# A change to a kernel

A Trainium2 kernel in raw Bass. Each change is traced through the code before it is run; then its result is given, and at the end why.

## The kernel

This version passes the check below. Parts that the changes do not touch are left out, as marked.

~~~python
from contextlib import ExitStack
import concourse.bass as bass
from concourse import mybir
F32 = mybir.dt.float32
F32R = mybir.dt.float32r
ALU = mybir.AluOpType
ACT = mybir.ActivationFunctionType
P = 128
RMS_EPS = 1e-6
LN_EPS = 1e-5
def resnorm_kernel(nc, x, x_t, adj, wq, bq, wk, bk, wv, bv, wo, bo, w1, b1, w2, b2,
                   alpha1, gamma1, alpha2, gamma2, out):
    B, N, D = x.shape
    F = w1.shape[1]
    H = 8
    DH = D // H
    NPAIR = H // 2
    PW = 64 + DH
    KT = D // P
    FT = F // P
    BPB = 2
    TB = BPB * N
    NT = TB // P
    QT = N // P
    NBLK = B // BPB
    STEPS = H * BPB
    T_LAG, C_LAG = 3, 4
    LAST = STEPS + C_LAG
    TAIL = 14
    SLOTS = T_LAG + 1
    SCALE = float(DH) ** -0.5
    QK0, VP, QKP = 2, NT, 2 * (NPAIR - 1)
    PROJ = QK0 + VP + QKP
    PARTS = (3, 3, 1, 2, 1, 2, 1, 2, 1, 2, 1, 1, 1, 1, 1, 1)
    assert sum(PARTS) == NPAIR * 2 * KT
    assert N == 256 and D == 384 and B % BPB == 0 and PROJ % 2 == 0
    xf = x.rearrange("b n d -> (b n) d")
    outf = out.rearrange("b n d -> (b n) d")
    adj_v = adj.rearrange("b (t p) k -> p (b t) k", p=P)
    with ExitStack() as ctx:
        cursor = [nc.sbuf_base + (-nc.sbuf_base) % 64]
        def put(name, shape, dt=F32, at=None):
            size = 4
            for n in shape[1:]:
# ... lines 45 to 49 left out
        def sem(name):
            return ctx.enter_context(nc.semaphore(name))
# ... lines 52 to 59 left out
        nbq, bkc, bvc = put("nbq", [P, NPAIR]), put("bkc", [P, NPAIR]), put("bvc", [P, NPAIR])
# ... lines 61 to 91 left out
        EARLY = 3
        LATE = 2 * D
# ... lines 94 to 97 left out
        psum = ctx.enter_context(nc.psum_tensor("psum", [P, 8, 512], F32))
        PROJ_BANK, SCORE_BANK, PT_BANK, CTX_BANK = (0, 1), (2, 3), (4, 5), (6, 7)
        WO_BANK = (2, 3, 4, 5)
        X1T_BANK = (6, 7, 2)
        F1_BANK = (3, 2)
        F2_BANK = (4, 5, 6, 7)
        WO_CHUNKS, W1_CHUNKS, W2_CHUNKS = NPAIR // 2, KT * (F // LATE), FT // 2
        NCHUNK = EARLY + WO_CHUNKS + W1_CHUNKS + W2_CHUNKS
        w_in = [sem(f"w_in{n}") for n in range(NCHUNK)]
        const_in = sem("const_in")
        xt_in = [sem(f"xt_in{k}") for k in range(KT)]
        adj_in = sem("adj_in")
        x_in = [sem(f"x_in{t}") for t in range(NT)]
        xg_in = [sem(f"xg_in{t}") for t in range(2)]
        out_dma = [sem(f"out_dma{t}") for t in range(NT)]
        dve_past, pool_past = sem("dve_past"), sem("pool_past")
        zero_done = sem("zero_done")
        const_done = sem("const_done")
        ident_done = sem("ident_done")
        first_hi, first_lo = [sem(f"first_hi{k}") for k in range(KT)], [sem(f"first_lo{k}") for k in range(KT)]
        wh_done = sem("wh_done")
        wl_done = sem("wl_done")
        proj_done = sem("proj_done")
        sc_done = sem("sc_done")
        pt_done = sem("pt_done")
        av_done = sem("av_done")
        wo_done = sem("wo_done")
        x1t_done = sem("x1t_done")
        f1_done = sem("f1_done")
# ... lines 127 to 138 left out
        proj_l = sem("proj_l")
# ... lines 140 to 165 left out
        rstd_done = sem("rstd_done")
        def since(eng, semaphore, count):
            if not (isinstance(count, int) and count <= 0):
                eng.wait_ge(semaphore, count)
        def parts_at(s):
            if s >= STEPS:
                return []
            n = sum(PARTS[:s])
            return [(1 + m // (2 * KT), m // KT % 2, m % KT) for m in range(n, n + PARTS[s])]
        def projected_before(s):
            return [(p, which) for p, which, k in parts_at(s - 1) if k == KT - 1] if s > 0 else []
        chunks = [("wq", 0), ("wk", 0), ("wv", 0)] + [("wo", n) for n in range(WO_CHUNKS)] \
            + [("w1", n) for n in range(W1_CHUNKS)] + [("w2", n) for n in range(W2_CHUNKS)]
        WO_WHOLE = EARLY + WO_CHUNKS
        W1_WHOLE = [WO_WHOLE + (k + 1) * (F // LATE) for k in range(KT)]
        W2_WHOLE = [W1_WHOLE[-1] + n + 1 for n in range(W2_CHUNKS)]
        def stage_of(c):
            return stage[c if c < EARLY else EARLY + (c - EARLY) % 2]
        def chunk_at(s):
            c = EARLY + s - 1
            return c if s >= 1 and c < NCHUNK else None
        def chunk_parts(c):
            name, n = chunks[c]
            s = stage_of(c)
            if name in ("wq", "wk"):
                h, l = (wq_h, wq_l) if name == "wq" else (wk_h, wk_l)
                parts = []
                for a in range(2):
                    src = s[:, 0:KT * D].rearrange("p (r a d) -> p r a d", a=2, d=DH)[:, :, a, :]
                    dst = [w[:, :, :].rearrange("p k (r c) -> p (k r) c", r=NPAIR)[:, :, 64 * a:64 * a + DH]
                           for w in (h, l)]
                    parts.append((src, *dst))
                return parts
            if name == "wv":
                return [(s[:, 0:KT * D].rearrange("p (k n) -> p k n", k=KT), wv_h[:, :, :], wv_l[:, :, :])]
            if name == "wo":
                v = s[:, :].rearrange("p (r n) -> p r n", r=2)
                return [(v[0:PW], wo_h[0:PW, 2 * n:2 * n + 2, :], wo_l[0:PW, 2 * n:2 * n + 2, :])]
            if name == "w1":
                k, m = divmod(n * LATE, F)
                return [(s[:, :], w1_h[:, k, m:m + LATE], w1_l[:, k, m:m + LATE])]
            v = s[:, :].rearrange("p (g n) -> p g n", g=2)
            return [(v, w2_h[:, 2 * n:2 * n + 2, :], w2_l[:, 2 * n:2 * n + 2, :])]
        pair_biases = [(bq, nbq), (bk, bkc), (bv, bvc)]
        NCONST = 2 * len(pair_biases) + 2 + 6
        block = ctx.enter_context(nc.Block())
        @block.sync
        def _(sp):
            def load_chunk(c):
                name, n = chunks[c]
                s = stage_of(c)
                if c >= EARLY + 2:
                    sp.wait_ge(wl_done, c - 1)
                if name in ("wq", "wk", "wv"):
                    w = {"wq": wq, "wk": wk, "wv": wv}[name]
                    sp.dma_start(s[:, 0:KT * D].rearrange("p (k n) -> p k n", k=KT),
                                 w.rearrange("(k p) n -> p k n", p=P)).then_inc(w_in[c], 16)
                elif name == "wo":
                    v = s[:, :].rearrange("p (r n) -> p r n", r=2)
                    src = wo.rearrange("(r a d) n -> a d r n", r=NPAIR, a=2)
                    for a in range(2):
                        sp.dma_start(v[64 * a:64 * a + DH], src[a, :, 2 * n:2 * n + 2, :]).then_inc(w_in[c], 16)
                elif name == "w1":
                    k, m = divmod(n * LATE, F)
                    sp.dma_start(s[:, :], w1[k * P:(k + 1) * P, m:m + LATE]).then_inc(w_in[c], 16)
                else:
                    sp.dma_start(s[:, :].rearrange("p (g n) -> p g n", g=2),
                                 w2[2 * n * P:2 * (n + 1) * P, :].rearrange("(g p) n -> p g n", p=P)
                                 ).then_inc(w_in[c], 16)
            def load_xt(i, odd, k):
                sp.dma_start(xt_raw[odd][:, k, :], x_t[k * P:(k + 1) * P, bass.ds(i * TB, TB)])\
                    .then_inc(xt_in[k], 16)
            def load_adj(i):
                sp.dma_start(nadj[:, :, :], adj_v[:, bass.ds(i * NT, NT), :]).then_inc(adj_in, 16)
            def load_x(dst, i, t, arrived):
                sp.dma_start(dst, xf[bass.ds(i * TB + t * P, P), :]).then_inc(arrived, 16)
            def loads_and_stores(i, odd, tail=True, more=True):
                if more:
                    sp.wait_ge(proj_done, i * PROJ if tail else QK0)
                    for k in range(KT):
                        if tail:
                            sp.wait_ge(xt_done, (i - 1) * KT + k + 1)
                        load_xt(i + 1, 1 - odd, k)
                if tail:
                    j = i - 1
                    for t in range(2):
                        sp.wait_ge(w_done, j * NT + t + 1)
                        load_x(xg[:, t, :], j, t + 2, xg_in[t])
                    for t in range(NT):
                        sp.wait_ge(out_done, j * NT + t + 1)
                        sp.dma_start(outf[bass.ds(j * TB + t * P, P), :], x1[:, t, :]).then_inc(out_dma[t], 16)
                else:
                    for c in range(EARLY, NCHUNK):
                        load_chunk(c)
                    sp.wait_ge(wl_done, NCHUNK)
                for t in range(NT):
                    since(sp, out_dma[t], i * 16)
                    load_x(x1[:, t, :], i, t, x_in[t])
                if more:
                    sp.wait_ge(max_done, i * (STEPS * QT) + STEPS * QT)
                    load_adj(i + 1)
                for t in range(2):
                    since(sp, w_done, i * NT - NT + t + 3)
                    load_x(xg[:, t, :], i, t, xg_in[t])
            for k in range(KT):
                load_xt(0, 0, k)
                if k == 0:
                    load_chunk(0)
            load_chunk(1)
            load_chunk(2)
            sp.wait_ge(zero_done, 1)
            for dram, tile in pair_biases:
                src = dram.rearrange("(r a d) -> a d r", r=NPAIR, a=2)
                for a in range(2):
                    sp.dma_start(tile[64 * a:64 * a + DH, :], src[a], allow_slow_non_contiguous=True).then_inc(const_in, 16)
            sp.dma_start(g1c[:, :], gamma1.rearrange("(k p) -> p k", p=P), allow_slow_non_contiguous=True).then_inc(const_in, 16)
            sp.dma_start(hb1[:, :], b1.rearrange("(f p) -> p f", p=P), allow_slow_non_contiguous=True).then_inc(const_in, 16)
            for tile, dram in ((bo_bc, bo), (gb2_bc, gamma1), (a1_bc, alpha1), (a2_bc, alpha2),
                               (g2_bc, gamma2), (junk, b2)):
                sp.dma_start(tile[:, :], dram.partition_broadcast(P)).then_inc(const_in, 16)
            load_adj(0)
            loads_and_stores(0, 0, tail=False)
# ... lines 288 to 292 left out
            for t in range(2):
                sp.wait_ge(w_done, j * NT + t + 1)
                load_x(xg[:, t, :], j, t + 2, xg_in[t])
            for t in range(NT):
                sp.wait_ge(out_done, j * NT + t + 1)
                sp.dma_start(outf[j * TB + t * P:j * TB + (t + 1) * P, :], x1[:, t, :]).then_inc(out_dma[t], 16)
            for t in range(NT):
                sp.wait_ge(out_dma[t], 16 * NBLK)
        @block.gpsimd
        def _(pool):
            def split_xt(i, odd, k):
                pool.wait_ge(xt_in[k], i * 16 + 16)
                pool.sem_inc(pool_past, 1)
                raw, high, low = xt_raw[odd][:, k, :], xt_h[odd][:, k, :], xt_l[odd][:, k, :]
                pool.tensor_scalar(high, raw, 1.0, 0.0, ALU.mult, ALU.add).then_inc(xt_hi, 1)
                pool.wait_ge(xt_hi, (i - 1) * KT + k + 1)
                pool.tensor_tensor(low, raw, high.bitcast(F32), ALU.subtract).then_inc(xt_done, 1)
            def first_split(k):
                pool.wait_ge(xt_in[k], 16)
                pool.tensor_scalar(xt_h[0][:, k, :], xt_raw[0][:, k, :], 1.0, 0.0, ALU.mult, ALU.add)\
                    .then_inc(first_hi[k], 1)
                pool.wait_ge(first_hi[k], 1)
                pool.tensor_tensor(xt_l[0][:, k, :], xt_raw[0][:, k, :], xt_h[0][:, k, :].bitcast(F32), ALU.subtract)\
                    .then_inc(first_lo[k], 1)
            def negate_adj(i):
                pool.wait_ge(adj_in, i * 16 + 16)
                pool.sem_inc(pool_past, 1)
                pool.tensor_scalar(nadj[:, :, :], nadj[:, :, :], -1.0, 0.0, ALU.mult, ALU.add).then_inc(nadj_done, 1)
            def normalise(i, s):
                pool.wait_ge(rec_done, i * STEPS + s + 1)
                pool.sem_inc(pool_past, 1)
                for q in range(QT):
                    c = s * QT + q
                    last = pool.tensor_scalar(prob[:, s % SLOTS, q * N:(q + 1) * N], prob[:, s % SLOTS, q * N:(q + 1) * N],
                                              rrec[:, c:c + 1], 0.0, ALU.mult, ALU.add)
                last.then_inc(prob_done, 1)
            def add_bo(i, t):
                pool.wait_ge(x_in[t], i * 16 + 16)
                pool.tensor_tensor(x1[:, t, :], x1[:, t, :], bo_bc[:, :], ALU.add).then_inc(x_done, 1)
            def add_xg(j, t):
                pool.wait_ge(xg_in[t % 2], j * 32 + 16 * (t // 2) + 16)
                pool.tensor_tensor(xg[:, t % 2, :], xg[:, t % 2, :], g2_bc[:, :], ALU.add).then_inc(xg_done, 1)
            def rsqrt_mean(sums, mean, root, t, eps, mean_done, root_done, count):
                pool.sem_inc(pool_past, 1)
# ... lines 337 to 340 left out
            def norm1_root(i, t):
                pool.wait_ge(sq1_done, i * NT + t + 1)
                rsqrt_mean(ss1, ms1, r1, t, RMS_EPS, ms1_done, r1_done, i * NT + t + 1)
            def add_b2(i, t):
                pool.wait_ge(x1t_done, i * KT + KT)
                pool.tensor_tensor(x1[:, t, :], x1[:, t, :], gb2_bc[:, :], ALU.add).then_inc(x1b_done, 1)
            def norm2_root(j, t):
                pool.wait_ge(sq2_done, j * NT + t + 1)
                rsqrt_mean(ss2, ms2, r2, t, RMS_EPS, ms2_done, r2_done, j * NT + t + 1)
            def layer_mean(j, t):
                pool.wait_ge(w_done, j * NT + t + 1)
                pool.sem_inc(pool_past, 1)
                pool.tensor_scalar(nmean[:, t:t + 1], sw[:, t:t + 1], -1.0 / D, 0.0, ALU.mult, ALU.add)\
                    .then_inc(nmean_done, 1)
            def layer_root(j, t):
                pool.wait_ge(var_done, j * NT + t + 1)
                rsqrt_mean(sv, msv, rstd, t, LN_EPS, msv_done, rstd_done, j * NT + t + 1)
            def tail_step(j, s):
                if s == 0:
                    for t in range(NT):
                        norm2_root(j, t)
                for t in range(NT):
                    if s == (2, 3, 6, 7)[t]:
                        layer_mean(j, t)
                    if s == (5, 6, 9, 10)[t]:
                        layer_root(j, t)
                if s in (4, 5):
                    add_xg(j, s - 2)
            def work(i, odd, tail=True, more=True):
                for s in range(STEPS):
                    if tail:
                        tail_step(i - 1, s)
                    normalise(i, s)
                    if more and s in (5, 7, 8):
                        split_xt(i + 1, 1 - odd, (5, 7, 8).index(s))
                for t in range(NT):
                    add_bo(i, t)
                for t in range(NT):
                    norm1_root(i, t)
                for t in range(NT):
                    add_b2(i, t)
                if more:
                    negate_adj(i + 1)
                for t in range(2):
                    add_xg(i, t)
            pool.memset(mhalf[:, :], -0.5)
            pool.memset(ident[:, :], 0.0).then_inc(ident_done, 1)
            pool.wait_ge(ident_done, 1)
            pool.affine_select(out=ident[:, :], in_=ident[:, :], compare_op=ALU.not_equal, fill=1.0, base=0,
                               pattern=[[-1, P]], channel_multiplier=1).then_inc(ident_done, 1)
            first_split(0)
            first_split(2)
            pool.wait_ge(const_in, 16 * NCONST)
            pool.tensor_scalar(nbq[:, :], nbq[:, :], -SCALE, 0.0, ALU.mult, ALU.add)
            pool.tensor_scalar(hb1[:, :], hb1[:, :], 0.5, 0.0, ALU.mult, ALU.add)
            pool.tensor_tensor(gb2_bc[:, :], gb2_bc[:, :], junk[:, :], ALU.add).then_inc(const_done, 1)
            negate_adj(0)
            work(0, 0, tail=False)
            with pool.Fori(1, NBLK - 2, 2) as i:
                work(i, 1)
                work(i + 1, 0)
            work(NBLK - 1, 1, more=False)
            for s in range(TAIL):
                tail_step(NBLK - 1, s)
        @block.scalar
        def _(act):
            def weights_high(c):
                act.wait_ge(w_in[c], 32 if chunks[c][0] == "wo" else 16)
                for staged, high, _ in chunk_parts(c):
                    last = act.activation(high, staged, ACT.Copy, scale=-SCALE if c == 0 else 1.0)
                last.then_inc(wh_done, 1)
            def proj_high(n, bank, dst, bias=None):
                act.wait_ge(proj_done, n + 1)
                src = psum[0:dst.shape[0], bank, 0:dst.shape[1]]
                if bias is None:
                    act.activation(dst, src, ACT.Copy).then_inc(proj_h, 1)
                else:
                    act.activation(dst, src, ACT.Identity, bias=bias).then_inc(proj_h, 1)
            def qk_high(i, p, which):
                n = i * PROJ + (which if p == 0 else QK0 + VP + 2 * (p - 1) + which)
                since(act, sc_done, i * STEPS + 4 * (p - 1))
                proj_high(n, PROJ_BANK[which], (qh, kh)[which][p % 2][0:PW, :], (nbq, bkc)[which][0:PW, p:p + 1])
            def v_high(i, t):
                since(act, av_done, i * STEPS)
                proj_high(i * PROJ + QK0 + t, PROJ_BANK[t % 2], v_h[:, t, :])
            def exponentials(i, s):
                for q in range(QT):
                    c = s * QT + q
                    act.wait_ge(max_done, i * (STEPS * QT) + c + 1)
                    part = prob[:, s % SLOTS, q * N:(q + 1) * N]
                    act.activation(part, part, ACT.Exp, bias=nmax[:, c:c + 1], scale=-1.0,
                                   accum_out=rsum[:, c:c + 1]).then_inc(exp_done, 1)
            def pt_high(i, s):
                act.wait_ge(pt_done, i * STEPS + s + 1)
                since(act, av_done, i * STEPS + s - 1)
                act.activation(pt_h[:, s % 2, :], psum[:, PT_BANK[s % 2], :], ACT.Copy).then_inc(pt_hi, 1)
# ... lines 437 to 442 left out
            def square1(i, t):
                act.wait_ge(t1_done, i * NT + t + 1)
                act.activation(psum[:, WO_BANK[t], 0:D], x1[:, t, :], ACT.Square,
                               accum_out=ss1[:, t:t + 1]).then_inc(sq1_done, 1)
            def x1t_high(i, k):
                act.wait_ge(x1t_done, i * KT + k + 1)
                act.activation(x1t_h[:, k, :], psum[:, X1T_BANK[k], :], ACT.Identity,
                               bias=g1c[:, k:k + 1]).then_inc(x1t_hi, 1)
# ... lines 451 to 458 left out
            def hidden_high(i, f):
                act.wait_ge(g_done, i * FT + f + 1)
                if f >= 4:
                    act.wait_ge(f2_step, i * 8 + f - 3)
                act.activation(g_h[:, f % 4, :], sil[:, f % 2, :], ACT.Copy).then_inc(g_hi, 1)
            def square2(j, t):
                act.wait_ge(z_done, j * NT + t + 1)
                act.activation(psum[:, F2_BANK[t], 0:D], x1[:, t, :], ACT.Square,
                               accum_out=ss2[:, t:t + 1]).then_inc(sq2_done, 1)
            def variance(j, t):
                act.wait_ge(nmean_done, j * NT + t + 1)
                since(act, var_done, j * NT + t)
                act.activation(junk[:, :], x1[:, t, :], ACT.Square, bias=nmean[:, t:t + 1],
                               accum_out=sv[:, t:t + 1]).then_inc(var_done, 1)
            def tail_step(j, s):
                if s == 0:
                    for t in range(NT):
                        square2(j, t)
                for t in range(NT):
                    if s == (6, 7, 10, 11)[t]:
                        variance(j, t)
            def work(i, odd, tail=True, more=True):
                for s in range(LAST + 1):
                    if tail:
                        tail_step(i - 1, s)
                    for p, which in projected_before(s):
                        if p < NPAIR:
                            qk_high(i, p, which)
                        elif more:
                            qk_high(i + 1, 0, which)
                    if s >= C_LAG + 2 and (s - C_LAG) % 2 == 0:
                        ctx_high(i, (s - C_LAG - 2) // 2)
                    if T_LAG <= s < STEPS + T_LAG:
                        pt_high(i, s - T_LAG)
                    if s < STEPS:
                        exponentials(i, s)
                    if not tail and chunk_at(s) is not None:
                        weights_high(chunk_at(s))
                if more:
                    v_high(i + 1, 0)
                for t in range(NT):
                    square1(i, t)
                if more:
                    v_high(i + 1, 1)
                for k in range(KT):
                    x1t_high(i, k)
                if more:
                    for t in range(2, NT):
                        v_high(i + 1, t)
                for f in range(FT):
                    silu_terms(i, f)
                    hidden_high(i, f)
            act.wait_ge(ident_done, 1)
            act.activation(r1[:, 0:1], mhalf[:, 0:1], ACT.Exp)
            act.wait_ge(zero_done, 1)
            for c in range(EARLY):
                weights_high(c)
                if c == 0:
                    act.wait_ge(xt_in[1], 16)
                    act.activation(xt_h[0][:, 1, :], xt_raw[0][:, 1, :], ACT.Copy).then_inc(first_hi[1], 1)
            act.wait_ge(const_done, 1)
            for which in range(2):
                qk_high(0, 0, which)
            for t in range(NT):
                v_high(0, t)
            work(0, 0, tail=False)
            with act.Fori(1, NBLK - 2, 2) as i:
                work(i, 1)
                work(i + 1, 0)
            work(NBLK - 1, 1, more=False)
            for s in range(TAIL):
                tail_step(NBLK - 1, s)
        @block.vector
        def _(dve):
            def low(dst, src, bias, high, done):
                if bias is None:
                    dve.tensor_tensor(dst, src, high.bitcast(F32), ALU.subtract).then_inc(done, 1)
                else:
                    dve.scalar_tensor_tensor(out=dst, in0=src, scalar=bias, in1=high.bitcast(F32),
                                             op0=ALU.add, op1=ALU.subtract).then_inc(done, 1)
            def weights_low(c):
                dve.wait_ge(wh_done, c + 1)
                for staged, high, lo in chunk_parts(c):
                    if c == 0:
                        last = dve.scalar_tensor_tensor(out=lo, in0=staged, scalar=-SCALE, in1=high.bitcast(F32),
                                                        op0=ALU.mult, op1=ALU.subtract)
                    else:
                        last = dve.tensor_tensor(lo, staged, high.bitcast(F32), ALU.subtract)
                last.then_inc(wl_done, 1)
            def qk_low(i, p, which):
                n = i * PROJ + (which if p == 0 else QK0 + VP + 2 * (p - 1) + which)
# ... lines 550 to 552 left out
            def v_low(i, t):
                dve.wait_ge(proj_h, i * PROJ + QK0 + t + 1)
                low(v_l[:, t, :], psum[:, PROJ_BANK[t % 2], 0:D], None, v_h[:, t, :], proj_l)
# ... lines 556 to 568 left out
            def reciprocals(i, s):
                dve.wait_ge(exp_done, i * (STEPS * QT) + (s + 1) * QT)
                dve.reciprocal(rrec[:, s * QT:(s + 1) * QT], rsum[:, s * QT:(s + 1) * QT]).then_inc(rec_done, 1)
            def pt_low(i, s):
                dve.wait_ge(pt_hi, i * STEPS + s + 1)
                low(pt_l[:, s % 2, :], psum[:, PT_BANK[s % 2], :], None, pt_h[:, s % 2, :], pt_lo)
# ... lines 575 to 580 left out
            def residual1(i, t):
                dve.wait_ge(wo_done, i * NT + t + 1)
                dve.wait_ge(x_done, i * NT + t + 1)
                dve.tensor_tensor(x1[:, t, :], psum[:, WO_BANK[t], 0:D], x1[:, t, :], ALU.add).then_inc(t1_done, 1)
            def norm1(i, t):
                dve.wait_ge(r1_done, i * NT + t + 1)
                dve.scalar_tensor_tensor(out=x1[:, t, :], in0=x1[:, t, :], scalar=r1[:, t:t + 1], in1=a1_bc[:, :],
                                         op0=ALU.mult, op1=ALU.mult).then_inc(x1_done, 1)
            def x1t_low(i, k):
                dve.wait_ge(x1t_hi, i * KT + k + 1)
                low(x1t_l[:, k, :], psum[:, X1T_BANK[k], :], g1c[:, k:k + 1], x1t_h[:, k, :], x1t_lo)
            def hidden(i, f):
                dve.wait_ge(tz_done, i * FT + f + 1)
                dve.scalar_tensor_tensor(out=sil[:, f % 2, :], in0=tnh[:, f % 2, :], scalar=1.0, in1=sil[:, f % 2, :],
                                         op0=ALU.add, op1=ALU.mult).then_inc(g_done, 1)
                dve.wait_ge(g_hi, i * FT + f + 1)
                low(g_l[:, f % 4, :], sil[:, f % 2, :], None, g_h[:, f % 4, :], g_lo)
            def residual2(j, t):
                dve.wait_ge(f2_done, j * NT + t + 1)
                dve.wait_ge(x1b_done, j * NT + t + 1)
                dve.tensor_tensor(x1[:, t, :], psum[:, F2_BANK[t], 0:D], x1[:, t, :], ALU.add).then_inc(z_done, 1)
            def times_alpha2(j, t):
                dve.wait_ge(sq2_done, j * NT + t + 1)
                dve.tensor_tensor(x1[:, t, :], x1[:, t, :], a2_bc[:, :], ALU.mult).then_inc(za_done, 1)
            def residual3(j, t):
                dve.wait_ge(za_done, j * NT + t + 1)
# ... lines 607 to 611 left out
            def layer_norm(j, t):
                dve.wait_ge(rstd_done, j * NT + t + 1)
                dve.tensor_scalar(x1[:, t, :], x1[:, t, :], nmean[:, t:t + 1], rstd[:, t:t + 1],
                                  ALU.add, ALU.mult).then_inc(out_done, 1)
            def tail_step(j, s):
                if s in (1, 2):
                    times_alpha2(j, 2 * s - 2)
                    times_alpha2(j, 2 * s - 1)
                for t in range(NT):
                    if s == (3, 4, 7, 8)[t]:
                        residual3(j, t)
                    if s == (8, 9, 12, 13)[t]:
                        layer_norm(j, t)
            def work(i, odd, tail=True, more=True):
                for s in range(LAST + 1):
                    if tail and s == 0:
                        residual2(i - 1, 0)
                        residual2(i - 1, 1)
                    if s < STEPS:
                        maxima(i, s)
                    if tail and s == 0:
                        residual2(i - 1, 2)
                        residual2(i - 1, 3)
                    for p, which in projected_before(s):
                        if p < NPAIR:
                            qk_low(i, p, which)
                        elif more:
                            qk_low(i + 1, 0, which)
                    if s >= C_LAG + 2 and (s - C_LAG) % 2 == 0:
                        ctx_low(i, (s - C_LAG - 2) // 2)
                    if 1 <= s <= STEPS:
                        reciprocals(i, s - 1)
                    if T_LAG <= s < STEPS + T_LAG:
                        pt_low(i, s - T_LAG)
                    if tail and s > 0:
                        tail_step(i - 1, s)
                    if not tail and chunk_at(s) is not None:
                        weights_low(chunk_at(s))
                if more:
                    v_low(i + 1, 0)
                for t in range(NT):
                    residual1(i, t)
                    if t > 0:
                        norm1(i, t - 1)
                if more:
                    v_low(i + 1, 1)
                norm1(i, NT - 1)
                for k in range(KT):
                    x1t_low(i, k)
                if more:
                    for t in range(2, NT):
                        v_low(i + 1, t)
                for f in range(FT):
                    hidden(i, f)
            for w in (nbq, bkc, bvc):
                last = dve.memset(w[:, :], 0.0)
            for w in (wq_h, wq_l, wk_h, wk_l):
                gaps = w[:, :, :].rearrange("p k (r c) -> p (k r) c", r=NPAIR)[:, :, DH:64]
                last = dve.memset(gaps.bitcast(F32), 0.0)
            for s in stage[EARLY:]:
                last = dve.memset(s[32:64, :], 0.0)
            last.then_inc(zero_done, 1)
            for c in range(EARLY):
                weights_low(c)
                if c == 0:
                    dve.wait_ge(first_hi[1], 1)
# ... lines 678 to 692 left out
        def _(pe):
            def three(o, ah, al, bh, bl, start=True, stop=True):
                pe.matmul(o, ah, bh, start=start, stop=False)
                pe.matmul(o, ah, bl, start=False, stop=False)
                return pe.matmul(o, al, bh, start=False, stop=stop)
            def qk_part(i, odd, p, which, k, first=False):
                n = i * PROJ + (which if p == 0 else QK0 + VP + 2 * (p - 1) + which)
                if k == 0:
                    since(pe, proj_l, n - 1)
                if p == 0 and first:
                    pe.wait_ge(first_lo[k], 1)
                elif p == 0:
                    pe.wait_ge(xt_done, (i - 1) * KT + k + 1)
                wh, wl = ((wq_h, wq_l), (wk_h, wk_l))[which]
                cols = slice(p * PW, (p + 1) * PW)
                last = three(psum[0:PW, PROJ_BANK[which], :], wh[:, k, cols], wl[:, k, cols],
                             xt_h[odd][:, k, :], xt_l[odd][:, k, :], start=(k == 0), stop=(k == KT - 1))
                if k == KT - 1:
                    last.then_inc(proj_done, 1)
            def v_tile(i, odd, t):
                n = i * PROJ + QK0 + t
                since(pe, proj_l, n - 1)
                tok = slice(t * P, (t + 1) * P)
                for k in range(KT):
                    last = three(psum[:, PROJ_BANK[t % 2], 0:D], xt_h[odd][:, k, tok], xt_l[odd][:, k, tok],
                                 wv_h[:, k, :], wv_l[:, k, :], start=(k == 0), stop=(k == KT - 1))
                last.then_inc(proj_done, 1)
            def scores(i, s):
                p, a, b = s // 4, s // 2 % 2, s % 2
                if s % 4 == 0:
                    pe.wait_ge(proj_l, i * PROJ + (2 if p == 0 else QK0 + VP + 2 * p))
                if s >= 2:
                    pe.wait_ge(max_done, i * (STEPS * QT) + (s - 1) * QT)
                else:
                    since(pe, tz_done, i * FT)
                rows = slice(64 * a, 64 * a + DH)
                for q in range(QT):
                    qs = slice(b * N + q * P, b * N + (q + 1) * P)
                    ks = slice(b * N, (b + 1) * N)
                    last = three(psum[:, SCORE_BANK[s % 2], q * N:(q + 1) * N],
                                 qh[p % 2][rows, qs], ql[p % 2][rows, qs], kh[p % 2][rows, ks], kl[p % 2][rows, ks])
                last.then_inc(sc_done, 1)
            def transposes(i, s):
                pe.wait_ge(prob_done, i * STEPS + s + 1)
# ... lines 737 to 740 left out
                for kt in range(QT):
                    for q in range(QT):
                        last = pe.transpose(psum[:, PT_BANK[s % 2], kt * N + q * P:kt * N + (q + 1) * P],
                                            prob[:, s % SLOTS, q * N + kt * P:q * N + (kt + 1) * P], ident[:, :])
                last.then_inc(pt_done, 1)
            def context(i, s):
                hd, b = s // 2, s % 2
                m = 64 if hd % 2 == 0 else DH
                if s == 0:
                    pe.wait_ge(proj_l, i * PROJ + QK0 + VP)
                if b == 0:
                    if hd >= 2:
                        pe.wait_ge(ctx_lo, i * H + hd - 1)
                    else:
                        since(pe, sq2_done, i * NT - NT + 3 + hd)
                pe.wait_ge(pt_lo, i * STEPS + s + 1)
                cols = slice(hd * DH, hd * DH + m)
                for kt in range(QT):
                    ps = slice(kt * N, (kt + 1) * N)
                    last = three(psum[0:m, CTX_BANK[hd % 2], b * N:(b + 1) * N],
                                 v_h[:, b * QT + kt, cols], v_l[:, b * QT + kt, cols],
                                 pt_h[:, s % 2, ps], pt_l[:, s % 2, ps], start=(kt == 0), stop=(kt == QT - 1))
                last.then_inc(av_done, 1)
            def out_proj(i, t, pairs):
                if pairs[0] == 0:
                    if t < 2:
                        pe.wait_ge(max_done, i * (STEPS * QT) + (STEPS - 1 + t) * QT)
                    else:
                        pe.wait_ge(pt_lo, i * STEPS + STEPS - 3 + t)
                tok = slice(t * P, (t + 1) * P)
                for p in pairs:
                    if t == 0:
                        pe.wait_ge(ctx_lo, i * H + 2 * (p + 1))
                        pe.wait_ge(wl_done, WO_WHOLE)
                    last = three(psum[:, WO_BANK[t], 0:D], ctx_h[0:PW, p, tok], ctx_l[0:PW, p, tok],
                                 wo_h[0:PW, p, :], wo_l[0:PW, p, :], start=(p == 0), stop=(p == NPAIR - 1))
                if pairs[-1] == NPAIR - 1:
                    last.then_inc(wo_done, 1)
            def x1_transposes(i, t):
                pe.wait_ge(x1_done, i * NT + t + 1)
                if t == 0:
                    pe.wait_ge(sq1_done, i * NT + 1)
                for k in range(KT):
                    last = pe.transpose(psum[:, X1T_BANK[k], t * P:(t + 1) * P],
                                        x1[:, t, k * P:(k + 1) * P], ident[:, :])
                    if t == NT - 1:
                        last.then_inc(x1t_done, 1)
            def ff1(i, f):
                if f == 0:
                    pe.wait_ge(sq1_done, i * NT + 2)
                if f >= 2:
                    pe.wait_ge(tz_done, i * FT + f - 1)
                fs = slice(f * P, (f + 1) * P)
                for k in range(KT):
                    if f == 0:
                        pe.wait_ge(x1t_lo, i * KT + k + 1)
                        pe.wait_ge(wl_done, W1_WHOLE[k])
                    last = three(psum[:, F1_BANK[f % 2], :], w1_h[:, k, fs], w1_l[:, k, fs],
                                 x1t_h[:, k, :], x1t_l[:, k, :], start=(k == 0), stop=(k == KT - 1))
                last.then_inc(f1_done, 1)
            def ff2(i, f):
                pe.wait_ge(g_lo, i * FT + f + 1)
                if f % 2 == 0:
                    pe.wait_ge(wl_done, W2_WHOLE[f // 2])
                for t in range(NT):
                    tok = slice(t * P, (t + 1) * P)
                    last = three(psum[:, F2_BANK[t], 0:D], g_h[:, f % 4, tok], g_l[:, f % 4, tok],
                                 w2_h[:, f, :], w2_l[:, f, :], start=(f == 0), stop=(f == FT - 1))
                    if f == FT - 1:
                        last.then_inc(f2_done, 1)
                if f < 8:
                    last.then_inc(f2_step, 1)
            def work(i, odd, more=True):
                for s in range(STEPS + C_LAG):
                    if s < STEPS:
                        scores(i, s)
                    if T_LAG <= s < STEPS + T_LAG:
                        transposes(i, s - T_LAG)
                    for p, which, k in parts_at(s):
                        if p < NPAIR:
                            qk_part(i, odd, p, which, k)
                        elif more:
                            qk_part(i + 1, 1 - odd, 0, which, k)
                    if more and s == STEPS + 1:
                        v_tile(i + 1, 1 - odd, 0)
                    if s == LAST - 1:
                        out_proj(i, 0, range(NPAIR - 1))
                    if s >= C_LAG:
                        context(i, s - C_LAG)
                out_proj(i, 1, range(NPAIR - 1))
                for t in range(2):
                    out_proj(i, t, range(NPAIR - 1, NPAIR))
                for t in range(2, NT):
                    out_proj(i, t, range(NPAIR))
                if more:
                    v_tile(i + 1, 1 - odd, 1)
                x1_transposes(i, 0)
                if more:
                    v_tile(i + 1, 1 - odd, 2)
                for t in range(1, NT):
                    x1_transposes(i, t)
                if more:
                    v_tile(i + 1, 1 - odd, 3)
                for f in range(FT + 2):
                    if f < FT:
                        ff1(i, f)
                    if f >= 2:
                        ff2(i, f - 2)
            pe.wait_ge(ident_done, 2)
            for which in range(2):
                pe.wait_ge(wl_done, which + 1)
                for k in range(KT):
                    qk_part(0, 0, 0, which, k, first=True)
            pe.wait_ge(wl_done, 3)
            for t in range(NT):
                v_tile(0, 0, t)
# ... lines 857 to 861 left out
_INS = ["x", "x_t", "adj"] + ["L0_gnn_" + n for n in (
    "wq", "bq", "wk", "bk", "wv", "bv", "wo", "bo", "w1", "b1", "w2", "b2", "alpha1", "gamma1", "alpha2", "gamma2")]
def kernel(**inputs):
# ... lines 865 to 873 left out
    for name in _INS:
        a = _np.ascontiguousarray(data[name])
        arrays[f"in_{name}_dram"] = a
        args.append(nc.dram_tensor(f"in_{name}_dram", a.shape, _mybir.dt.from_np(a.dtype), kind="ExternalInput").ap())
    out = nc.dram_tensor("out_0_dram", x.shape, _mybir.dt.from_np(x.dtype), kind="ExternalOutput").ap()
# ... lines 879 to 882 left out
~~~

## The check

Each version is built for the chip and then run in the instruction-level simulator with its race detector on. The run must end, and the outputs must be finite and agree with the reference within bounds. A version can fail by a data race, a semaphore race, a deadlock, NaN or inf, wrong values, a read of memory that it has not written, or a refusal by the build. The simulator fills memory that was never written with NaN and refuses most reads of bytes that still belong to an earlier tile.

## Change 1, to the kernel above

~~~diff
--- before.py
+++ after.py
@@ -31,7 +31,7 @@
     SCALE = float(DH) ** -0.5
     QK0, VP, QKP = 2, NT, 2 * (NPAIR - 1)
     PROJ = QK0 + VP + QKP
-    PARTS = (3, 3, 1, 2, 1, 2, 1, 2, 1, 2, 1, 1, 1, 1, 1, 1)
+    PARTS = (3, 3, 0, 3, 1, 2, 1, 2, 1, 2, 1, 1, 1, 1, 1, 1)
     assert sum(PARTS) == NPAIR * 2 * KT
     assert N == 256 and D == 384 and B % BPB == 0 and PROJ % 2 == 0
     xf = x.rearrange("b n d -> (b n) d")
@@ -104,6 +104,7 @@
         WO_CHUNKS, W1_CHUNKS, W2_CHUNKS = NPAIR // 2, KT * (F // LATE), FT // 2
         NCHUNK = EARLY + WO_CHUNKS + W1_CHUNKS + W2_CHUNKS
         w_in = [sem(f"w_in{n}") for n in range(NCHUNK)]
+        qk_bias_in = sem("qk_bias_in")
         const_in = sem("const_in")
         xt_in = [sem(f"xt_in{k}") for k in range(KT)]
         adj_in = sem("adj_in")
@@ -112,11 +113,14 @@
         out_dma = [sem(f"out_dma{t}") for t in range(NT)]
         dve_past, pool_past = sem("dve_past"), sem("pool_past")
         zero_done = sem("zero_done")
+        bias_done = sem("bias_done")
         const_done = sem("const_done")
         ident_done = sem("ident_done")
         first_hi, first_lo = [sem(f"first_hi{k}") for k in range(KT)], [sem(f"first_lo{k}") for k in range(KT)]
         wh_done = sem("wh_done")
         wl_done = sem("wl_done")
+        pool_w_hi = sem("pool_w_hi")
+        pool_w_lo = sem("pool_w_lo")
         proj_done = sem("proj_done")
         sc_done = sem("sc_done")
         pt_done = sem("pt_done")
@@ -176,9 +180,19 @@
             return [(p, which) for p, which, k in parts_at(s - 1) if k == KT - 1] if s > 0 else []
         chunks = [("wq", 0), ("wk", 0), ("wv", 0)] + [("wo", n) for n in range(WO_CHUNKS)] \
             + [("w1", n) for n in range(W1_CHUNKS)] + [("w2", n) for n in range(W2_CHUNKS)]
-        WO_WHOLE = EARLY + WO_CHUNKS
+        WO_WHOLE = EARLY + WO_CHUNKS - 1
         W1_WHOLE = [WO_WHOLE + (k + 1) * (F // LATE) for k in range(KT)]
         W2_WHOLE = [W1_WHOLE[-1] + n + 1 for n in range(W2_CHUNKS)]
+        def splits(c):
+            late = c - EARLY + 1
+            return (c + 1, 0) if late <= 0 else (EARLY + (late + 1) // 2, late // 2)
+        def arrivals(c):
+            return 32 if chunks[c][0] == "wo" else 16
+        def wait_split(eng, c):
+            by_dve, by_pool = splits(c)
+            eng.wait_ge(wl_done, by_dve)
+            if by_pool > 0:
+                eng.wait_ge(pool_w_lo, by_pool)
         def stage_of(c):
             return stage[c if c < EARLY else EARLY + (c - EARLY) % 2]
         def chunk_at(s):
@@ -207,15 +221,21 @@
             v = s[:, :].rearrange("p (g n) -> p g n", g=2)
             return [(v, w2_h[:, 2 * n:2 * n + 2, :], w2_l[:, 2 * n:2 * n + 2, :])]
         pair_biases = [(bq, nbq), (bk, bkc), (bv, bvc)]
-        NCONST = 2 * len(pair_biases) + 2 + 6
+        NCONST = 2 + 2 + 6
         block = ctx.enter_context(nc.Block())
         @block.sync
         def _(sp):
             def load_chunk(c):
                 name, n = chunks[c]
                 s = stage_of(c)
+                if c == EARLY:
+                    sp.wait_ge(zero_done, 3)
                 if c >= EARLY + 2:
-                    sp.wait_ge(wl_done, c - 1)
+                    by_dve, by_pool = splits(c - 2)
+                    if (c - EARLY) % 2 == 0:
+                        sp.wait_ge(wl_done, by_dve)
+                    else:
+                        sp.wait_ge(pool_w_lo, by_pool)
                 if name in ("wq", "wk", "wv"):
                     w = {"wq": wq, "wk": wk, "wv": wv}[name]
                     sp.dma_start(s[:, 0:KT * D].rearrange("p (k n) -> p k n", k=KT),
@@ -257,7 +277,7 @@
                 else:
                     for c in range(EARLY, NCHUNK):
                         load_chunk(c)
-                    sp.wait_ge(wl_done, NCHUNK)
+                    wait_split(sp, NCHUNK - 1)
                 for t in range(NT):
                     since(sp, out_dma[t], i * 16)
                     load_x(x1[:, t, :], i, t, x_in[t])
@@ -267,17 +287,21 @@
                 for t in range(2):
                     since(sp, w_done, i * NT - NT + t + 3)
                     load_x(xg[:, t, :], i, t, xg_in[t])
-            for k in range(KT):
-                load_xt(0, 0, k)
-                if k == 0:
-                    load_chunk(0)
-            load_chunk(1)
-            load_chunk(2)
-            sp.wait_ge(zero_done, 1)
-            for dram, tile in pair_biases:
+            def load_pair_bias(n, arrived):
+                dram, tile = pair_biases[n]
                 src = dram.rearrange("(r a d) -> a d r", r=NPAIR, a=2)
                 for a in range(2):
-                    sp.dma_start(tile[64 * a:64 * a + DH, :], src[a], allow_slow_non_contiguous=True).then_inc(const_in, 16)
+                    sp.dma_start(tile[64 * a:64 * a + DH, :], src[a], allow_slow_non_contiguous=True).then_inc(arrived, 16)
+            load_xt(0, 0, 0)
+            load_chunk(0)
+            load_xt(0, 0, 1)
+            load_chunk(1)
+            load_xt(0, 0, 2)
+            sp.wait_ge(zero_done, 1)
+            for n in range(2):
+                load_pair_bias(n, qk_bias_in)
+            load_chunk(2)
+            load_pair_bias(2, const_in)
             sp.dma_start(g1c[:, :], gamma1.rearrange("(k p) -> p k", p=P), allow_slow_non_contiguous=True).then_inc(const_in, 16)
             sp.dma_start(hb1[:, :], b1.rearrange("(f p) -> p f", p=P), allow_slow_non_contiguous=True).then_inc(const_in, 16)
             for tile, dram in ((bo_bc, bo), (gb2_bc, gamma1), (a1_bc, alpha1), (a2_bc, alpha2),
@@ -314,6 +338,12 @@
                 pool.wait_ge(first_hi[k], 1)
                 pool.tensor_tensor(xt_l[0][:, k, :], xt_raw[0][:, k, :], xt_h[0][:, k, :].bitcast(F32), ALU.subtract)\
                     .then_inc(first_lo[k], 1)
+            def split_weights(c):
+                pool.wait_ge(w_in[c], arrivals(c))
+                (staged, high, low), = chunk_parts(c)
+                pool.tensor_scalar(high, staged, 1.0, 0.0, ALU.mult, ALU.add).then_inc(pool_w_hi, 1)
+                pool.wait_ge(pool_w_hi, splits(c)[1])
+                pool.tensor_tensor(low, staged, high.bitcast(F32), ALU.subtract).then_inc(pool_w_lo, 1)
             def negate_adj(i):
                 pool.wait_ge(adj_in, i * 16 + 16)
                 pool.sem_inc(pool_past, 1)
@@ -360,7 +390,7 @@
                     for t in range(NT):
                         norm2_root(j, t)
                 for t in range(NT):
-                    if s == (2, 3, 6, 7)[t]:
+                    if s == (3, 4, 7, 8)[t]:
                         layer_mean(j, t)
                     if s == (5, 6, 9, 10)[t]:
                         layer_root(j, t)
@@ -371,8 +401,10 @@
                     if tail:
                         tail_step(i - 1, s)
                     normalise(i, s)
-                    if more and s in (5, 7, 8):
-                        split_xt(i + 1, 1 - odd, (5, 7, 8).index(s))
+                    if not tail and s % 2 == 0 and chunk_at(s) is not None:
+                        split_weights(chunk_at(s))
+                    if more and s in (1, 3, 7):
+                        split_xt(i + 1, 1 - odd, (1, 3, 7).index(s))
                 for t in range(NT):
                     add_bo(i, t)
                 for t in range(NT):
@@ -390,8 +422,9 @@
                                pattern=[[-1, P]], channel_multiplier=1).then_inc(ident_done, 1)
             first_split(0)
             first_split(2)
+            pool.wait_ge(qk_bias_in, 4 * 16)
+            pool.tensor_scalar(nbq[:, :], nbq[:, :], -SCALE, 0.0, ALU.mult, ALU.add).then_inc(bias_done, 1)
             pool.wait_ge(const_in, 16 * NCONST)
-            pool.tensor_scalar(nbq[:, :], nbq[:, :], -SCALE, 0.0, ALU.mult, ALU.add)
             pool.tensor_scalar(hb1[:, :], hb1[:, :], 0.5, 0.0, ALU.mult, ALU.add)
             pool.tensor_tensor(gb2_bc[:, :], gb2_bc[:, :], junk[:, :], ALU.add).then_inc(const_done, 1)
             negate_adj(0)
@@ -405,7 +438,7 @@
         @block.scalar
         def _(act):
             def weights_high(c):
-                act.wait_ge(w_in[c], 32 if chunks[c][0] == "wo" else 16)
+                act.wait_ge(w_in[c], arrivals(c))
                 for staged, high, _ in chunk_parts(c):
                     last = act.activation(high, staged, ACT.Copy, scale=-SCALE if c == 0 else 1.0)
                 last.then_inc(wh_done, 1)
@@ -492,7 +525,7 @@
                         pt_high(i, s - T_LAG)
                     if s < STEPS:
                         exponentials(i, s)
-                    if not tail and chunk_at(s) is not None:
+                    if not tail and s % 2 == 1 and chunk_at(s) is not None:
                         weights_high(chunk_at(s))
                 if more:
                     v_high(i + 1, 0)
@@ -510,17 +543,18 @@
                     hidden_high(i, f)
             act.wait_ge(ident_done, 1)
             act.activation(r1[:, 0:1], mhalf[:, 0:1], ACT.Exp)
-            act.wait_ge(zero_done, 1)
+            act.wait_ge(zero_done, 2)
             for c in range(EARLY):
                 weights_high(c)
                 if c == 0:
                     act.wait_ge(xt_in[1], 16)
                     act.activation(xt_h[0][:, 1, :], xt_raw[0][:, 1, :], ACT.Copy).then_inc(first_hi[1], 1)
-            act.wait_ge(const_done, 1)
+            act.wait_ge(bias_done, 1)
             for which in range(2):
                 qk_high(0, 0, which)
             for t in range(NT):
                 v_high(0, t)
+            act.wait_ge(const_done, 1)
             work(0, 0, tail=False)
             with act.Fori(1, NBLK - 2, 2) as i:
                 work(i, 1)
@@ -645,7 +679,7 @@
                         pt_low(i, s - T_LAG)
                     if tail and s > 0:
                         tail_step(i - 1, s)
-                    if not tail and chunk_at(s) is not None:
+                    if not tail and s % 2 == 1 and chunk_at(s) is not None:
                         weights_low(chunk_at(s))
                 if more:
                     v_low(i + 1, 0)
@@ -665,9 +699,11 @@
                     hidden(i, f)
             for w in (nbq, bkc, bvc):
                 last = dve.memset(w[:, :], 0.0)
+            last.then_inc(zero_done, 1)
             for w in (wq_h, wq_l, wk_h, wk_l):
                 gaps = w[:, :, :].rearrange("p k (r c) -> p (k r) c", r=NPAIR)[:, :, DH:64]
                 last = dve.memset(gaps.bitcast(F32), 0.0)
+            last.then_inc(zero_done, 1)
             for s in stage[EARLY:]:
                 last = dve.memset(s[32:64, :], 0.0)
             last.then_inc(zero_done, 1)
@@ -709,14 +745,16 @@
                              xt_h[odd][:, k, :], xt_l[odd][:, k, :], start=(k == 0), stop=(k == KT - 1))
                 if k == KT - 1:
                     last.then_inc(proj_done, 1)
-            def v_tile(i, odd, t):
+            def v_tile(i, odd, t, ks=range(KT)):
                 n = i * PROJ + QK0 + t
-                since(pe, proj_l, n - 1)
+                if ks[0] == 0:
+                    since(pe, proj_l, n - 1)
                 tok = slice(t * P, (t + 1) * P)
-                for k in range(KT):
+                for k in ks:
                     last = three(psum[:, PROJ_BANK[t % 2], 0:D], xt_h[odd][:, k, tok], xt_l[odd][:, k, tok],
                                  wv_h[:, k, :], wv_l[:, k, :], start=(k == 0), stop=(k == KT - 1))
-                last.then_inc(proj_done, 1)
+                if ks[-1] == KT - 1:
+                    last.then_inc(proj_done, 1)
             def scores(i, s):
                 p, a, b = s // 4, s // 2 % 2, s % 2
                 if s % 4 == 0:
@@ -771,7 +809,7 @@
                 for p in pairs:
                     if t == 0:
                         pe.wait_ge(ctx_lo, i * H + 2 * (p + 1))
-                        pe.wait_ge(wl_done, WO_WHOLE)
+                        wait_split(pe, WO_WHOLE)
                     last = three(psum[:, WO_BANK[t], 0:D], ctx_h[0:PW, p, tok], ctx_l[0:PW, p, tok],
                                  wo_h[0:PW, p, :], wo_l[0:PW, p, :], start=(p == 0), stop=(p == NPAIR - 1))
                 if pairs[-1] == NPAIR - 1:
@@ -794,14 +832,14 @@
                 for k in range(KT):
                     if f == 0:
                         pe.wait_ge(x1t_lo, i * KT + k + 1)
-                        pe.wait_ge(wl_done, W1_WHOLE[k])
+                        wait_split(pe, W1_WHOLE[k])
                     last = three(psum[:, F1_BANK[f % 2], :], w1_h[:, k, fs], w1_l[:, k, fs],
                                  x1t_h[:, k, :], x1t_l[:, k, :], start=(k == 0), stop=(k == KT - 1))
                 last.then_inc(f1_done, 1)
             def ff2(i, f):
                 pe.wait_ge(g_lo, i * FT + f + 1)
                 if f % 2 == 0:
-                    pe.wait_ge(wl_done, W2_WHOLE[f // 2])
+                    wait_split(pe, W2_WHOLE[f // 2])
                 for t in range(NT):
                     tok = slice(t * P, (t + 1) * P)
                     last = three(psum[:, F2_BANK[t], 0:D], g_h[:, f % 4, tok], g_l[:, f % 4, tok],
@@ -821,17 +859,16 @@
                             qk_part(i, odd, p, which, k)
                         elif more:
                             qk_part(i + 1, 1 - odd, 0, which, k)
-                    if more and s == STEPS + 1:
-                        v_tile(i + 1, 1 - odd, 0)
+                    if more and s in (STEPS, STEPS + 1):
+                        v_tile(i + 1, 1 - odd, 0, range(KT - 1) if s == STEPS else range(KT - 1, KT))
                     if s == LAST - 1:
                         out_proj(i, 0, range(NPAIR - 1))
                     if s >= C_LAG:
                         context(i, s - C_LAG)
                 out_proj(i, 1, range(NPAIR - 1))
-                for t in range(2):
-                    out_proj(i, t, range(NPAIR - 1, NPAIR))
-                for t in range(2, NT):
-                    out_proj(i, t, range(NPAIR))
+                out_proj(i, 2, range(1))
+                for t in range(NT):
+                    out_proj(i, t, (range(3, 4), range(3, 4), range(1, 4), range(4))[t])
                 if more:
                     v_tile(i + 1, 1 - odd, 1)
                 x1_transposes(i, 0)
~~~

### Trace

1. Hunks in order.
 - `PARTS`: (3,3,1,2,…) becomes (3,3,0,3,…).
 - New semaphores: `qk_bias_in`, `bias_done`, `pool_w_hi`, `pool_w_lo`.
 - `WO_WHOLE` becomes an index; `splits`, `arrivals` and `wait_split` are added.
 - `NCONST` becomes 10.
 - sync: `load_chunk` waits for `zero_done` 3 and then for `wl_done` or `pool_w_lo` by parity; loads are reordered.
 - gpsimd: `split_weights` for even s; `layer_mean` one step later; `split_xt` at s = 1, 3, 7; the `nbq` scaling now follows `qk_bias_in`.
 - scalar: `weights_high` only on odd s; `zero_done` 2; `bias_done` before `qk_high`, `const_done` before `work`.
 - vector: `weights_low` only on odd s; `zero_done` incremented three times.
 - tensor: `v_tile` split by k; the weight waits become `wait_split`; `out_proj` reordered.

2. `PARTS`. The new sum is 3+3+0+3+1+2+1+2+1+2+6 = 24 = NPAIR·2·KT with KT = 3. At s=3, m = 6..8 gives pair 2, which 0, k = 0..2. From s=4 on the running count equals the old one, so `projected_before(4)` still names (2,0). At k=0 the wait is `since(pe, proj_l, n - 1)` with n = 8, so 7, which `qk_low(1,0)` at s=1 reaches. Nothing lost here.

3. Chunk numbers. `f2_step` at 8 per block with `if f < 8` and `f >= 4` waiting for f-3 fits FT = 12, F = 1536. Then WO, W1 and W2 chunks are 2, 6 and 6, and NCHUNK = 17. `chunk_at(s)` is s+2, so s=1..14 gives c=3..16. Odd s gives c = 3, 5, …, 15 (seven, ACT and DVE); even s gives c = 4, …, 16 (seven, Pool). `splits(3)` = (4,0), `splits(4)` = (4,1), `splits(9)` = (7,3), `splits(16)` = (10,7). These agree with three early increments of `wl_done` plus one per odd chunk.

4. Stage reuse. `stage_of` alternates by (c-3)%2, so odd c uses stage[3] and even c uses stage[4]. `load_chunk(5)` waits for `wl_done` 4 (chunk 3 split) and `load_chunk(6)` for `pool_w_lo` 1 (chunk 4 split). Both cover the previous user of the stage. `WO_WHOLE` = 4 is the last wo chunk, `W1_WHOLE` = 6, 8, 10 and `W2_WHOLE` = 11..16, all last indices. These agree.

5. Does the other semaphore of the weight split, `wh_done`, follow the new numbering? The writer is `weights_high(c)`: `last.then_inc(wh_done, 1)`, run for c = 0, 1, 2 and now only for c = 3, 5, 7, 9, 11, 13, 15. The reader is `weights_low(c)`: `dve.wait_ge(wh_done, c + 1)`. No hunk touches that line: the hunks around it end at offset +34 (`-510,17 +543,18`) and resume at +34 (`-645,7 +679,7`). Pool's split raises `pool_w_hi`, not `wh_done`.

6. Values by hand.
 - c=0, 1, 2: waits for 1, 2, 3; increments reach 1, 2, 3.
 - s=1, c=3: waits for 4; ACT's fourth increment gives 4. Passes.
 - s=3, c=5: waits for 6; ACT's increment at s=3 gives only 5. The sixth comes from `weights_high(7)` at s=5.
 - s=13, c=15: waits for 16; the total over the whole kernel is 3+7 = 10.
 
 So even if ACT ran ahead freely, c=9 would need 10, which only c=15 supplies, and c=11 would need 12, which never comes.

7. Can ACT reach s=5 while DVE waits at s=3? In ACT's s=4, `exponentials(0, 4)` waits for `max_done` 4·2+0+1 = 9. DVE issues `maxima(i, s)` at the head of each s, so after s=3 the count it can reach is 4·QT = 8. The body of `maxima` is left out, but `scores` waiting for `(s - 1) * QT` shows two increments per step. DVE's `maxima(0, 4)` stands after the blocked `weights_low(5)` in the same stream. ACT therefore stops at s=4 and never issues `weights_high(7)`. DVE holds for 6 with 5 arrived. The Trainium skill's overview says each engine has its own instruction stream and meets others only through semaphores, so nothing steps round the wait. Even apart from `maxima`, step 6's total of 10 leaves the wait for 12 unmet.

8. Could anything fail before s=3 of block 0? Constants: two pair biases at two DMAs give `qk_bias_in` 64, matched by `4 * 16`; `const_in` receives 2 (bv) + 2 + 6 = 10, matched by `NCONST`. `nbq` is scaled after 64 and ACT waits for `bias_done`. The bias DMAs wait for `zero_done` 1, raised after the three bias memsets. The gap memsets precede `zero_done` 2, which ACT awaits before writing `wq_h`. The stage memsets precede `zero_done` 3, awaited at `c == EARLY`, so rows 48..63 of the wo stage are zero under the DMAs. No earlier fault appears.

9. `split_xt` at s=1, 3, 7. `load_xt(i+1)` follows `proj_done` i·PROJ, by which every projection of block i-1 has read `xt_h[1 - odd]`; Pool then waits for `xt_in`. For block 0 the wait is QK0 = 2 and buffer 1 is fresh. The wait that closes this is `sp.wait_ge(proj_done, i * PROJ if tail else QK0)`.

10. `split_weights(4)`: `(staged, high, low), = chunk_parts(c)` unpacks one triple, since wo, w1 and w2 all return one. Its `pool_w_hi` wait is 1 for c=4, 2 for c=6, matched by its own increments, and it separates the high write from the low read. All operands are in SBUF, so the skill's rule that GpSimd has no PSUM access is kept.

11. `v_tile` in two halves: bank 0 stays open from s=16 to s=17. `parts_at(16)` is empty, and transposes use banks 4 and 5, context 6 and 7. The printed code does not start another group in bank 0. `out_proj(i, 2, range(1))` opens bank 4 after `pt_lo` i·16+15, which covers s=14, the last user of that bank. Neither spot disturbs a group.

12. `layer_mean` at s=3 precedes `variance` at s=6 for t=0, and `layer_root` still waits for `var_done`. The order holds.

13. Weighing: one fault, certain on every schedule, is `dve.wait_ge(wh_done, c + 1)` left on the old numbering while only odd late chunks increment `wh_done`. DVE is expected to stop in block 0 at s=3 waiting for 6 with 5 present, ACT at s=4 on `max_done`, and the rest behind them. The forecast is a deadlock.

Verdict before the run: it deadlocks (chance of passing: 2 in 100).

### Result

The version deadlocked.

~~~text
DeadlockException: Deadlock detected!
simulate(): machine quiescent with 34 timeline(s) still parked — deadlock:
  core 0 I-1424: parked on SemWait { wait: SyncWait { sync_type: semaphore, id: 169, ant_name: Some("max_done"), wait_mode: sem_ge_imm, wait_value: Some(9), wait_reg: None }, receive_overhead_ns: 8 }
  core 0 I-162: parked on SemWait { wait: SyncWait { sync_type: semaphore, id: 146, ant_name: Some("wl_done"), wait_mode: sem_ge_imm, wait_value: Some(5), wait_reg: None }, receive_overhead_ns: 0 }
  core 0 I-2924: parked on SemWait { wait: SyncWait { sync_type: semaphore, id: 145, ant_name: Some("wh_done"), wait_mode: sem_ge_imm, wait_value: Some(6), wait_reg: None }, receive_overhead_ns: 7 }
  core 0 I-4588: parked on SemWait { wait: SyncWait { sync_type: semaphore, id: 171, ant_name: Some("pt_lo"), wait_mode: sem_ge_imm, wait_value: Some(2), wait_reg: None }, receive_overhead_ns: 29 }
[cut]
~~~

## Trying a fix

Steps 5 to 7 found it. In the cut message, I-2924 waits for `wh_done` 6 (`weights_low(5)`), I-1424 for `max_done` 9 and I-162 for `wl_done` 5. The wait must count odd late chunks, as `splits(c)[0]` does; `wh_done` has no other printed wait.

~~~diff
--- before.py
+++ after.py
@@ -572,5 +572,5 @@
                                              op0=ALU.add, op1=ALU.subtract).then_inc(done, 1)
             def weights_low(c):
-                dve.wait_ge(wh_done, c + 1)
+                dve.wait_ge(wh_done, splits(c)[0])
                 for staged, high, lo in chunk_parts(c):
                     if c == 0:
~~~

`splits(c)[0]` gives 1, 2, 3 for the early chunks and 4 to 10 for c = 3, 5, …, 15, exactly the counts that ACT's increments reach, so each low split still follows its own high split. No semaphore or buffer is added. The remaining risk is a fault later than s=3 that the deadlock hid, such as in the reordered `out_proj`; the printed waits there agree, so a pass is likely. Chance of passing: 88 in 100.

The patched version passed the check.

The pass confirms that the weight hand-over completes and that the check finds no later fault behind the stop. It cures the fault: each wait now names the count of its own chunk's high split, so no order is added and nothing of the change is given up. No hunk was tested alone, and the patched version was not run on a chip.

## Why change 1 failed

The deciding rule comes from the code's counts: a wait must ask for what its own producer has raised by then, not for the chunk's index. Before the change every late chunk went through ACT, so `c + 1` was exact. A chip would hang too (not run): the total is 10, while c=11 waits for 12. The Trainium skill's page on hangs names unsatisfiable semaphore waits as a cause.

The trace in hindsight. Step 6 decided it, after step 5 noticed that no hunk touched the `wh_done` wait; both hold.

Step 7 leaned on the left-out `maxima` for two increments per step; the stops in the first run bear that out. Step 3 inferred FT = 12 from `f2_step`, since the shape of `w1` is not printed; the wait at c=5 does not depend on it.

The deadlocked run did not itself exercise steps 11 and 12, and of step 9 it reached at most the block-0 case (`split_xt` at s=1). The patched version keeps those lines and passed with them.

To carry over. When work that increments a semaphore once per chunk is shared out to another engine, recount every wait on that semaphore against the increments the first engine still makes, including the intermediate one (`wh_done`) whose wait the change does not touch.
